# A change to a kernel

A Trainium2 kernel in Tile for eight cores. Each change is traced through the code before it is run; then its result is given, and at the end why.

## The inputs

From the reference program:

~~~python
kernel_name = 'mk_seq_preln_d1_jaxref_r8_a25577'
_drawn_inputs = setup_float32
def setup_float32(seed: int=0):
    np.random.seed(seed)
    _w = jnp.asarray
    def _L0_attn_setup():
        import jax, jax.numpy as jnp
        import numpy as np
        import math
        D_MODEL = 256
        N_HEADS = 16
        D_HEAD = 128
        BATCH = 2
        SEQ = 256
        key = jax.random.key(0)
        ks = jax.random.split(key, 5)
        std = 0.02
        x = jax.random.normal(ks[0], (BATCH, SEQ, D_MODEL), dtype=jnp.float32)
        W_Q = std * jax.random.normal(ks[1], (N_HEADS, D_HEAD, D_MODEL), dtype=jnp.float32)
        W_K = std * jax.random.normal(ks[2], (N_HEADS, D_HEAD, D_MODEL), dtype=jnp.float32)
        W_V = std * jax.random.normal(ks[3], (N_HEADS, D_HEAD, D_MODEL), dtype=jnp.float32)
        W_O = std * jax.random.normal(ks[4], (N_HEADS, D_MODEL, D_HEAD), dtype=jnp.float32)
        return {'x': x, 'W_Q': W_Q, 'W_K': W_K, 'W_V': W_V, 'W_O': W_O}
    _L0_attn_in = _L0_attn_setup()
    def _L0_ffn_setup():
        import jax, jax.numpy as jnp
        import numpy as np
        LN_EPS = 1e-05
        Q_EPS = 1e-05
        def ternary_quantize(w):
            scale = jnp.mean(jnp.abs(w))
            return jnp.clip(jnp.round(w / (scale + Q_EPS)), -1.0, 1.0)
        def layernorm(x, gamma, beta):
            mu = jnp.mean(x, axis=-1, keepdims=True)
            var = jnp.mean(jnp.square(x - mu), axis=-1, keepdims=True)
            return (x - mu) * jax.lax.rsqrt(var + LN_EPS) * gamma + beta
        key = jax.random.key(0)
        k_x, k_w = jax.random.split(key)
        B, S, D_IN, D_OUT = (4, 256, 256, 256)
        x = jax.random.normal(k_x, (B, S, D_IN), dtype=jnp.float32)
        std = np.sqrt(2.0 / D_OUT).astype(np.float32)
        weight = jax.random.normal(k_w, (D_OUT, D_IN), dtype=jnp.float32) * std
        bias = jnp.zeros((D_OUT,), dtype=jnp.float32)
        ln_gamma = jnp.ones((D_IN,), dtype=jnp.float32)
        ln_beta = jnp.zeros((D_IN,), dtype=jnp.float32)
        return {'x': x, 'weight': weight, 'bias': bias, 'ln_gamma': ln_gamma, 'ln_beta': ln_beta}
    _L0_ffn_in = _L0_ffn_setup()
    _d = {'L0_attn_x': _L0_attn_in['x'], 'L0_attn_W_Q': _L0_attn_in['W_Q'], 'L0_attn_W_K': _L0_attn_in['W_K'], 'L0_attn_W_V': _L0_attn_in['W_V'], 'L0_attn_W_O': _L0_attn_in['W_O'], 'L0_ffn_weight': _L0_ffn_in['weight'], 'L0_ffn_bias': _L0_ffn_in['bias'], 'L0_ffn_ln_gamma': _L0_ffn_in['ln_gamma'], 'L0_ffn_ln_beta': _L0_ffn_in['ln_beta']}
    _x0 = _d['L0_attn_x']
    _d['L0_attn_x'] = jax.random.normal(jax.random.fold_in(jax.random.key(0), 1), (2, 1024, 256), dtype=_x0.dtype)
    del _x0
    return _d
def setup_float32(seed=0):
    import zlib
    import numpy as np
    out = dict(_drawn_inputs(seed))
    spreads = {'L0_ffn_bias': (0.0, 0.8), 'L0_ffn_ln_gamma': (1.0, 0.2), 'L0_ffn_ln_beta': (0.0, 0.1)}
    factors = {'L0_attn_W_Q': 8.0, 'L0_attn_W_K': 8.0}
    for name, (base, spread) in spreads.items():
        noise = np.random.default_rng([zlib.crc32(name.encode()), seed]).standard_normal(out[name].shape)
        drawn = base * np.exp(spread * noise) if base else spread * noise
        out[name] = jnp.asarray(drawn.astype(out[name].dtype))
    for name, factor in factors.items():
        out[name] = (out[name] * factor).astype(out[name].dtype)
    return out
def setup_inputs():
    return {k: jnp.asarray(v).astype(jnp.bfloat16) for k, v in setup_float32(0).items()}
~~~

## The kernel

This version passes the check below.

~~~python
import concourse.bass as bass
import concourse.tile as tile
from concourse import mybir
from concourse.masks import make_identity
ACT = mybir.ActivationFunctionType
ALU = mybir.AluOpType
AX = mybir.AxisListType
ET = mybir.EngineType
BF = mybir.dt.bfloat16
F32 = mybir.dt.float32
SCALE = 128.0 ** -0.5
GROUPS = [list(range(8))]
VS = 130
CLAMP = 60.0
SAFE = (2.0 ** -64, 2.0 ** 85)
CH = {
    "H": (512, 512, [(0,), (1,), (2,), (3,), (4,), (5, 7), (6,)]),
    "M": (256, 256, [(0, 1), (2, 3)]),
    "L": (0, 256, [(0, 1)]),
}
class Op:
    def __init__(self, name, engs, deps, prio, fn, acq=None, rel=None, lat=200, ready=0.0):
        self.name, self.engs, self.deps, self.prio, self.fn = name, engs, [d for d in deps if d], prio, fn
        self.acq, self.rel, self.lat, self.ready = acq, rel, lat, ready
        self.done = None
WEIGHT = {"D": 1.3}
class Plan:
    def __init__(self, slots):
        self.ops, self.free = [], dict(slots)
    def op(self, *a, **k):
        o = Op(*a, **k)
        self.ops.append(o)
        return o
    def run(self):
        todo = sorted(self.ops, key=lambda o: o.prio)
        busy, events, t = {}, [], 0.0
        while todo:
            started = True
            while started:
                started = False
                for o in todo:
                    if o.ready > t or any(d.done is None or d.done > t for d in o.deps):
                        continue
                    if o.acq and self.free[o.acq] == 0:
                        continue
                    _, dur, e = min((max(t, busy.get(e, 0.0)) + d * WEIGHT.get(e, 1.0), d, e) for e, d in o.engs.items())
                    if busy.get(e, 0.0) > t:
                        continue
                    busy[e] = t + dur
                    o.done = t + dur + o.lat
                    if o.acq:
                        self.free[o.acq] -= 1
                    if o.rel:
                        events.append((o.done, o.rel))
                    o.fn(e)
                    todo.remove(o)
                    started = True
                    break
            later = [v for v in busy.values() if v > t] + [v for v, _ in events if v > t]
            later += [o.ready for o in todo if o.ready > t]
            later += [o.done for o in self.ops if o.done is not None and o.done > t]
            assert later or not todo, [o.name for o in todo]
            if not later:
                break
            t = min(later)
            for ev in [v for v in events if v[0] <= t]:
                self.free[ev[1]] += 1
                events.remove(ev)
        return t
def input_shard_spec():
    return {}
def kernel(tc, ins, outs):
    nc = tc.nc
    out = outs[0]
    pid = nc.partition_id()
    with tc.sbuf_pool(name="keep", bufs=1) as kp:
        flag = kp.tile([1, 1], mybir.dt.int32, name="flag")
        attend(tc, ins, out, pid, flag)
        unsafe = nc.values_load(flag[0:1, 0:1], min_val=0, max_val=64)
    with tc.If(unsafe != 0, preferred_fallthrough_block=False):
        exact(tc, ins, out)
def attend(tc, ins, out, pid, flag):
    nc = tc.nc
    x = ins["L0_attn_x"]
    wq, wk, wv, wo = (ins["L0_attn_" + n] for n in ("W_Q", "W_K", "W_V", "W_O"))
    wf = ins["L0_ffn_weight"]
    b = pid % 2
    g = pid // 2
    with (
        tc.sbuf_pool(name="const", bufs=1) as cp,
        tc.sbuf_pool(name="work", bufs=2) as wp,
        tc.sbuf_pool(name="pt", bufs=40) as pp,
        tc.psum_pool(name="ps_s", bufs=3) as pss,
        tc.psum_pool(name="ps_z", bufs=2) as psz,
        tc.psum_pool(name="ps_m", bufs=3) as psm,
        tc.manual_schedule(engines={ET.PE, ET.Activation, ET.DVE, ET.Pool, ET.SP}),
    ):
        nc.scalar.preload_act_table_set("natural_log_exp_and_others")
        xs = cp.tile([128, 8, 256], BF, name="xs")
        xr = x[:, :, :].rearrange("b (t p) d -> p (b t) d", p=128)
        def load_x(eng, i):
            eng.dma_start(out=xs[:, 2 * i:2 * i + 2, :], in_=xr[:, bass.ds(b * 8 + 2 * i, 2), :])
        wn = {n: cp.tile([128, 4, 256], BF, name="wn_" + n) for n in "kqv"}
        won = cp.tile([128, 4, 2, 128], BF, name="won")
        def load_w(eng, n, w):
            eng.dma_start(out=wn[n][:], in_=w[bass.ds(g * 4, 4), :, :].rearrange("h e d -> e h d"))
        load_x(nc.sync, 0)
        load_x(nc.scalar, 1)
        load_w(nc.sync, "k", wk)
        load_x(nc.scalar, 2)
        load_x(nc.sync, 3)
        load_w(nc.scalar, "q", wq)
        load_w(nc.sync, "v", wv)
        nc.sync.dma_start(out=won[:], in_=wo[bass.ds(g * 4, 4), :, :].rearrange("h (m p) e -> p h m e", p=128))
        wfn = cp.tile([128, 2, 256], BF, name="wfn")
        nc.sync.dma_start(out=wfn[:], in_=wf[:, :].rearrange("(m p) i -> p m i", p=128))
        gam = cp.tile([128, 2], BF, name="gam")
        bet = cp.tile([128, 2], BF, name="bet")
        bia = cp.tile([1, 256], BF, name="bia")
        nc.sync.dma_start(out=gam[:], in_=ins["L0_ffn_ln_gamma"][:].rearrange("(m p) -> p m", p=128))
        nc.sync.dma_start(out=bet[:], in_=ins["L0_ffn_ln_beta"][:].rearrange("(m p) -> p m", p=128))
        nc.sync.dma_start(out=bia[:], in_=ins["L0_ffn_bias"][:].unsqueeze(0))
        xown = {}
        for c, (t0, n, _) in CH.items():
            T = n // 8
            xown[c] = cp.tile([2 * T, 256], BF, name="xown" + c)
            for bb in range(2):
                nc.sync.dma_start(out=xown[c][bb * T:(bb + 1) * T, :], in_=x[bb, bass.ds(pid * T + t0, T), :])
        dum = cp.tile([128, 512], BF, name="dum")
        nc.vector.memset(dum[:], 0.0)
        eps = cp.tile([128, 1], F32, name="eps")
        nc.vector.memset(eps[:], 1e-5)
        ident = cp.tile([128, 128], BF, name="ident")
        make_identity(nc, ident[:])
        ones = cp.tile([128, 128], BF, name="ones")
        nc.gpsimd.memset(ones[:], 1.0)
        ones32 = cp.tile([128, 128], F32, name="ones32")
        nc.gpsimd.memset(ones32[:], 1.0)
        va = cp.tile([128, 8, 4, VS], BF, name="va")
        nc.gpsimd.memset(va[:, :, :, 128:129], 1.0)
        wT = {n: cp.tile([128, 2, 4, 128], BF, name="wT_" + n) for n in "kqv"}
        woT = cp.tile([128, 4, 2, 128], BF, name="woT")
        xnT = cp.tile([128, 2, 1024], BF, name="xnT")
        kT = cp.tile([128, 4, 1024], BF, name="kT")
        qT = cp.tile([128, 4, 1024], BF, name="qT")
        zT = cp.tile([128, 4, 1024], BF, name="zT")
        xoT = {c: cp.tile([128, 2, CH[c][1] // 4], BF, name="xoT" + c) for c in CH}
        send = {c: cp.tile([128, 8, 2, CH[c][1] // 8], BF, name="send" + c) for c in CH}
        recv = {c: cp.tile([128, 2, 8, CH[c][1] // 8], BF, name="recv" + c) for c in CH}
        every = {c: cp.tile([CH[c][1] // 4, 8, 258], BF, name="every" + c) for c in CH}
        wqT = cp.tile([128, 2, 256], BF, name="wqT")
        wgT = cp.tile([128, 2, 256], BF, name="wgT")
        bias_bc = cp.tile([128, 256], F32, name="bias_bc")
        nws_bc = cp.tile([128, 256], F32, name="nws_bc")
        thr = cp.tile([128, 2], F32, name="thr")
        rall = cp.tile([128, 4, 8], F32, name="rall")
        recips = []
        plan = Plan({"mm": 3, "s": 3, "z": 2})
        T = {}
        def mm(shape, dt=F32):
            return psm.tile(shape, dt, name="mm", tag="mm")
        def copy(e, o, i):
            (nc.vector.tensor_copy if e == "D" else nc.scalar.copy)(o, i)
        PC = 0.53
        def pe(name, cols, deps, prio, fn, acq=None, ready=0.0, n=1):
            return plan.op(name, {"P": cols * PC + 20}, deps, prio, lambda e: fn(), acq=acq, ready=ready, lat=215)
        def evac(name, cols, deps, prio, fn, rel="mm", two=False, only=None):
            d = {"D": (cols / (2 if two else 1) + 64) / 0.96, "A": (cols + 62) / 1.2}
            return plan.op(name, {k: v for k, v in d.items() if only is None or k in only}, deps, prio, fn,
                           rel=rel, lat=165)
        def dve(name, dur, deps, prio, fn, **k):
            return plan.op(name, {"D": dur}, deps, prio, lambda e: fn(), lat=150, **k)
        def act(name, dur, deps, prio, fn, **k):
            return plan.op(name, {"A": dur}, deps, prio, lambda e: fn(), lat=175, **k)
        def pool(name, dur, deps, prio, fn, **k):
            return plan.op(name, {"O": dur}, deps, prio, lambda e: fn(), lat=k.pop("lat", 150), **k)
        def dummies():
            for _ in range(2):
                d = mm([128, 512])
                for _ in range(4):
                    nc.tensor.matmul(d[:], dum[:, 0:128], dum[:], start=True, stop=True)
        pe("dummies", 6400, [], 0, dummies)
        def w_transpose(n, prio, ready):
            def f():
                T["w", n] = mm([128, 8, 128], BF)
                for d in range(2):
                    for h in range(4):
                        nc.tensor.transpose(T["w", n][:, d * 4 + h, :], wn[n][:, h, d * 128:(d + 1) * 128], ident[:])
            o = pe("wt" + n, 1100, [], prio, f, acq="mm", ready=ready)
            return evac("wte" + n, 1024, [o], prio + 1,
                        lambda e: copy(e, wT[n][:].rearrange("p d h e -> p (d h) e"), T["w", n][:]), two=True)
        def wo_transpose(prio, ready):
            def f():
                T["wo"] = mm([128, 8, 128], BF)
                for h in range(4):
                    for m in range(2):
                        nc.tensor.transpose(T["wo"][:, h * 2 + m, :], won[:, h, m, :], ident[:])
            o = pe("wto", 1100, [], prio, f, acq="mm", ready=ready)
            return evac("wtoe", 1024, [o], prio + 1, lambda e: copy(
                e, woT[:].rearrange("p h m e -> p (h m) e"), T["wo"][:]), two=True)
        mv = cp.tile([128, 8, 2], F32, name="mv")
        rs = cp.tile([128, 8], F32, name="rs")
        nb = cp.tile([128, 8], F32, name="nb")
        def ln_pair(i, prio, ready, other):
            st = wp.tile([128, 2, 6], F32, name="st", bufs=4)
            xn = wp.tile([128, 2, 256], BF, name="xn", bufs=4)
            t = slice(2 * i, 2 * i + 2)
            def f_ag():
                for j in range(2):
                    nc.vector.bn_aggr(mv[:, 2 * i + j, :], st[:, j, :])
            def f_xn(e, j):
                k = 2 * i + j
                if e == "A":
                    nc.scalar.activation(xn[:, j, :], xs[:, k, :], ACT.Identity, bias=nb[:, k:k + 1], scale=rs[:, k:k + 1])
                else:
                    (nc.vector if e == "D" else nc.gpsimd).tensor_scalar(
                        xn[:, j, :], xs[:, k, :], mv[:, k, 0:1], rs[:, k:k + 1], ALU.subtract, ALU.mult)
            a = [dve(f"st{i}{j}", 335, [], prio, lambda j=j: nc.vector.bn_stats(st[:, j, :], xs[:, 2 * i + j, :]),
                     ready=ready) for j in range(2)]
            a = dve(f"ag{i}", 150, a, prio, f_ag)
            a = act(f"ln{i}", 188, [a], prio - 9, lambda: nc.scalar.activation(rs[:, t], mv[:, t, 1], ACT.Ln, bias=eps[:]))
            a = act(f"ex{i}", 95, [a], prio - 9, lambda: nc.scalar.activation(rs[:, t], rs[:, t], ACT.Exp, scale=-0.5))
            c = a
            if other == "A":
                c = dve(f"nb{i}", 70, [a], prio - 9, lambda: nc.vector.scalar_tensor_tensor(
                    nb[:, 2 * i:2 * i + 1], mv[:, 2 * i, 0:1], -1.0, rs[:, 2 * i:2 * i + 1], ALU.mult, ALU.mult))
            x0 = plan.op(f"xn{i}0", {"A": 493} if other == "A" else {"O": 900}, [c], prio - 8, lambda e: f_xn(e, 0), lat=170)
            x1 = plan.op(f"xn{i}1", {"D": 256}, [a], prio - 8, lambda e: f_xn(e, 1), lat=150)
            def f_t():
                T["x", i] = mm([128, 2, 2, 128], BF)
                for j in (1, 0):
                    for d in range(2):
                        nc.tensor.transpose(T["x", i][:, d, j, :], xn[:, j, d * 128:(d + 1) * 128], ident[:])
            o = pe(f"xt{i}", 600, [x0, x1], prio - 9, f_t, acq="mm")
            return evac(f"xte{i}", 512, [o], prio - 9, lambda e: copy(
                e, xnT[:, :, i * 256:(i + 1) * 256].rearrange("p d (j t) -> p d j t", j=2), T["x", i][:]), two=True)
        def proj(n, h, hf, deps, prio):
            dst = kT if n == "k" else qT
            def f():
                T[n, h, hf] = mm([128, 512])
                for d in range(2):
                    nc.tensor.matmul(T[n, h, hf][:], wT[n][:, d, h, :], xnT[:, d, hf * 512:(hf + 1) * 512],
                                     start=(d == 0), stop=(d == 1))
            o = pe(f"proj{n}{h}{hf}", 1024, deps, prio, f, acq="mm")
            return evac(f"proje{n}{h}{hf}", 512, [o], prio,
                        lambda e: copy(e, dst[:, h, hf * 512:(hf + 1) * 512], T[n, h, hf][:]))
        def vproj(t, deps, prio):
            def f():
                T["v", t] = mm([128, 4, 128])
                for d in range(2):
                    nc.tensor.matmul(T["v", t][:].rearrange("p h e -> p (h e)"), xnT[:, d, t * 128:(t + 1) * 128],
                                     wT["v"][:, d, :, :].rearrange("p h e -> p (h e)"),
                                     start=(d == 0), stop=(d == 1))
            o = pe(f"v{t}", 1024, deps, prio, f, acq="mm")
            return evac(f"ve{t}", 512, [o], prio, lambda e: copy(e, va[:, t, :, 0:128], T["v", t][:]))
        loc, pdone = {}, {}
        def scores(h, c, i, deps, prio):
            t0, nq, groups = CH[c]
            ms = groups[i]
            cols, col, diag = [], 0, []
            for m in ms:
                q0 = max(t0, m * 128)
                cols.append((m, col, q0, t0 + nq - q0))
                if m * 128 >= t0:
                    diag.append(col)
                col += t0 + nq - q0
            def f():
                s = T["s", h, c, i] = pss.tile([128, 512], F32, name="s")
                p = T["p", h, c, i] = pp.tile([128, 768], BF, name="p")
                for m, co, q0, n in cols:
                    loc[h, c, m] = (p, co, q0)
                    nc.tensor.matmul(s[:, co:co + n], kT[:, h, m * 128:(m + 1) * 128],
                                     qT[:, h, q0:q0 + n], start=True, stop=True)
            sc = wp.tile([128, 512], F32, name="sc", bufs=6)
            def f_c():
                nc.vector.tensor_scalar(sc[:, 0:col], T["s", h, c, i][:, 0:col], CLAMP / SCALE, -CLAMP / SCALE,
                                        ALU.min, ALU.max)
            def f_e():
                nc.scalar.activation(T["p", h, c, i][:, 0:col], sc[:, 0:col], ACT.Exp, scale=SCALE)
            def f_m():
                p = T["p", h, c, i]
                k = len(diag)
                st = diag[1] - diag[0] if k > 1 else 128
                ap = p[:, diag[0]:diag[0] + k * st].rearrange("p (k n) -> p k n", k=k)[:, :, 0:128]
                nc.gpsimd.affine_select(ap, ap, pattern=[[0, k], [1, 128]], compare_op=ALU.is_ge,
                                        fill=0.0, base=0, channel_multiplier=-1)
            o = pe(f"s{h}{c}{i}", col, deps, prio, f, acq="s")
            o = plan.op(f"c{h}{c}{i}", {"D": (col + 64) / 0.96}, [o], prio, lambda e: f_c(), rel="s", lat=165)
            o = plan.op(f"e{h}{c}{i}", {"A": (col + 62) / 1.2}, [o], prio, lambda e: f_e(), lat=175)
            if diag:
                o = pool(f"m{h}{c}{i}", 350 if len(diag) > 1 else 245, [o], prio, f_m)
            for m in ms:
                pdone[h, c, m] = o
        def pv(h, c, jj, deps, prio):
            j0 = CH[c][0] // 128 + jj * 2
            def f():
                zp = T["z", h, c, jj] = psz.tile([128, 2, 256], F32, name="zp")
                for k in range(2):
                    j = j0 + k
                    for m in range(j + 1):
                        p, col, q0 = loc[h, c, m]
                        o = col + j * 128 - q0
                        nc.tensor.matmul(zp[:, k, 0:129], p[:, o:o + 128], va[:, m, h, 0:129],
                                         start=(m == 0), stop=(m == j))
            r = rall[:, h, j0:j0 + 2]
            z = wp.tile([128, 2, 128], BF, name="z", bufs=16)
            def f_z(e):
                zp = T["z", h, c, jj]
                if e == "D":
                    nc.vector.tensor_tensor(z[:], zp[:, :, 0:128], r.unsqueeze(2).to_broadcast([128, 2, 128]),
                                            ALU.mult)
                else:
                    for k in range(2):
                        nc.scalar.activation(z[:, k, :], zp[:, k, 0:128], ACT.Copy, scale=rall[:, h, j0 + k:j0 + k + 1])
            def f_t():
                pt = T["zt", h, c, jj] = mm([128, 256], BF)
                for k in range(2):
                    nc.tensor.transpose(pt[:, k * 128:(k + 1) * 128], z[:, k, :], ident[:])
            ms = range(j0 + 2)
            o = pe(f"pv{h}{c}{jj}", 131 * (2 * j0 + 3), deps + [pdone[h, c, m] for m in ms], prio, f, acq="z")
            rc = dve(f"rc{h}{c}{jj}", 77, [o], prio, lambda: nc.vector.reciprocal(r, T["z", h, c, jj][:, :, 128]))
            o = plan.op(f"zn{h}{c}{jj}", {"D": 335, "A": 520}, [rc], prio, f_z, rel="z", lat=170)
            o = pe(f"zt{h}{c}{jj}", 256, [o], prio - 1, f_t, acq="mm")
            t0 = CH[c][0] + jj * 256
            recips.append(rc)
            return evac(f"zte{h}{c}{jj}", 256, [o], prio - 1,
                        lambda e: copy(e, zT[:, h, t0:t0 + 256], T["zt", h, c, jj][:]), two=True)
        def oproj(c, m, zdeps, prio):
            t0, n, _ = CH[c]
            def part(hs):
                def f():
                    if hs[0] == 0:
                        T["o", c, m] = mm([128, 8, n // 8])
                    for h in hs:
                        nc.tensor.matmul(T["o", c, m][:].rearrange("p s t -> p (s t)"), woT[:, h, m, :],
                                         zT[:, h, t0:t0 + n], start=(h == 0), stop=(h == 3))
                return f
            groups = [(0, 1, 2, 3)] if c == "H" else [(0, 1, 2), (3,)]
            o = None
            for gr in groups:
                o = pe(f"o{c}{m}{gr[0]}", n * len(gr), [o] + [d for h in gr for d in zdeps[h]], prio, part(gr),
                       acq="mm" if gr[0] == 0 else None)
            return evac(f"oe{c}{m}", n, [o], prio, lambda e: copy(e, send[c][:, :, m, :], T["o", c, m][:]))
        def ffn_prep(prio, ready):
            wab = wp.tile([128, 1], F32, name="wab", bufs=1)
            up = wp.tile([128, 512], BF, name="up", bufs=1)
            dn = wp.tile([128, 512], BF, name="dn", bufs=1)
            gamf = wp.tile([128, 2], F32, name="gamf", bufs=1)
            betb = wp.tile([128, 2, 128], BF, name="betb", bufs=1)
            a = dve("wab", 602, [], prio, lambda: nc.vector.tensor_reduce(
                wab[:], wfn[:].rearrange("p m i -> p (m i)"), AX.X, ALU.add, apply_absolute_value=True), ready=ready)
            def f1():
                T["f1"] = mm([128, 1])
                nc.tensor.matmul(T["f1"][:], ones32[:], wab[:], start=True, stop=True)
            a = pe("f1", 200, [a], prio, f1, acq="mm")
            def thr_():
                nc.vector.tensor_scalar(thr[:, 0:1], T["f1"][:], 0.5 / 65536, 0.5e-5, ALU.mult, ALU.add)
                nc.vector.tensor_scalar(thr[:, 1:2], T["f1"][:], -0.5 / 65536, -0.5e-5, ALU.mult, ALU.add)
            a = dve("thr", 140, [a], prio, thr_, rel="mm")
            def f2():
                T["f2"] = mm([128, 2, 2, 128], BF)
                for i in range(2):
                    for m in range(2):
                        nc.tensor.transpose(T["f2"][:, i, m, :], wfn[:, m, i * 128:(i + 1) * 128], ident[:])
            t = pe("f2", 600, [a], prio, f2, acq="mm")
            def tern():
                pf = T["f2"][:].rearrange("p i m o -> p (i m o)")
                nc.vector.tensor_scalar(up[:], pf, thr[:, 0:1], None, ALU.is_gt)
                nc.vector.tensor_scalar(dn[:], pf, thr[:, 1:2], None, ALU.is_lt)
            a = dve("tern", 800, [t], prio, tern, rel="mm")
            a = pool("wqT", 1217, [a], prio, lambda: nc.gpsimd.tensor_tensor(
                wqT[:].rearrange("p i o -> p (i o)"), up[:], dn[:], ALU.subtract))
            k = pool("gamf", 125, [], prio, lambda: nc.gpsimd.tensor_copy(gamf[:], gam[:]), ready=ready + 500)
            w = [pool(f"wg{i}", 894, [a, k], prio, lambda i=i: nc.gpsimd.tensor_scalar(
                wgT[:, i, :], wqT[:, i, :], gamf[:, i:i + 1], None, ALU.mult)) for i in range(2)]
            k = pool("betb", 340, [], prio, lambda: nc.gpsimd.tensor_copy(
                betb[:], bet[:].unsqueeze(2).to_broadcast([128, 2, 128])), ready=ready + 1000)
            def f3():
                psb = T["f3"] = mm([128, 2, 256])
                for i in range(2):
                    nc.tensor.matmul(psb[:, 0, :], betb[:, i, :], wqT[:, i, :], start=(i == 0), stop=False)
                nc.tensor.matmul(psb[:, 0, :], ones[0:1, :], bia[:], start=False, stop=True)
                for i in range(2):
                    nc.tensor.matmul(psb[:, 1, :], ones[:], wgT[:, i, :], start=(i == 0), stop=(i == 1))
            a = pe("f3", 1500, [k] + w, prio, f3, acq="mm")
            a1 = dve("bias", 330, [a], prio, lambda: nc.vector.tensor_copy(bias_bc[:], T["f3"][:, 0, :]))
            a2 = dve("nws", 330, [a, a1], prio, lambda: nc.vector.tensor_scalar(
                nws_bc[:], T["f3"][:, 1, :], -1.0, None, ALU.mult), rel="mm")
            return [a1, a2] + w
        def xown_transpose(c, prio, ready):
            n = CH[c][1] // 4
            def f():
                T["xo", c] = mm([128, 2, n], BF)
                for m in range(2):
                    nc.tensor.transpose(T["xo", c][:, m, :], xown[c][:, m * 128:(m + 1) * 128], ident[0:n, 0:n])
            o = pe("xo" + c, 2 * n + 250, [], prio, f, acq="mm", ready=ready)
            return evac("xoe" + c, 2 * n, [o], prio, lambda e: copy(e, xoT[c][:], T["xo", c][:]), two=True)
        def exchange1(c, deps, prio):
            def f():
                with tc.collective(replica_groups=GROUPS, shared_outs=[recv[c][:]], sems=1, stream="a" + c) as cc:
                    (s,) = cc.sems
                    inc = cc.remote_dma_broadcast_einops(recv[c][:], send[c][:], remote_sem=s,
                                                         rearrange="R P S m t -> S P m R t")
                    cc.wait_inc(s, inc, acquire=[recv[c][:]])
            return pool("x1" + c, 100, deps, prio, f, lat=2500)
        def row_flags(y, n, prio):
            ext = wp.tile([128, 2], F32, name="ext", bufs=1)
            bad = wp.tile([128, 2], F32, name="badrow", bufs=1)
            def f_a():
                rr = rall[:].rearrange("p h j -> p (h j)")
                nc.vector.tensor_reduce(ext[:, 0:1], rr, AX.X, ALU.max)
                nc.vector.tensor_reduce(ext[:, 1:2], rr, AX.X, ALU.min)
            def f_b():
                nc.vector.tensor_scalar(bad[:, 0:1], ext[:, 0:1], 1.0 / SAFE[0], None, ALU.is_gt)
                nc.vector.tensor_scalar(bad[:, 1:2], ext[:, 1:2], 1.0 / SAFE[1], None, ALU.is_lt)
            def f_p():
                T["rf"] = mm([n, 2])
                nc.tensor.matmul(T["rf"][:], ones32[:, 0:n], bad[:], start=True, stop=True)
            a = dve("ext", 200, recips, prio + 2, f_a)
            a = dve("badrow", 150, [a], prio + 2, f_b)
            a = pe("rf", 100, [a], prio + 2, f_p, acq="mm")
            return dve("rfe", 80, [a], prio + 2, lambda: nc.vector.tensor_scalar(
                y[:, 256:258], T["rf"][:], 1.0, None, ALU.min), rel="mm")
        def f_bad():
            T["bad"] = mm([1, 16])
            nc.tensor.matmul(T["bad"][:], ones[0:64, 0:1], every["L"][:, :, 256:258], start=True, stop=True)
        def tail(c, deps, prio):
            n = CH[c][1] // 4
            rv = recv[c][:].rearrange("p m (g b) t -> p g m (b t)", b=2)
            slots = [xoT[c][:]] + [rv[:, gg] for gg in range(4)]
            def f_px():
                px = T["px", c] = psz.tile([n, 2, 128], F32, name="zp")
                for m in range(2):
                    for k, sl in enumerate(slots):
                        nc.tensor.matmul(px[:, m, :], sl[:, m], ident[:], start=(k == 0), stop=(k == 4))
            def f_py():
                py = T["py", c] = mm([n, 256])
                for m in range(2):
                    for k, sl in enumerate(slots):
                        nc.tensor.matmul(py[:], sl[:, m], wgT[:, m, :], start=(m + k == 0), stop=(m == 1 and k == 4))
            st = wp.tile([n, 6], F32, name="st2" + c)
            mv = wp.tile([n, 2], F32, name="mv2" + c)
            rs = wp.tile([n, 1], F32, name="rs2" + c)
            rb = wp.tile([n, 256], F32, name="rb" + c)
            t = wp.tile([n, 256], F32, name="t" + c)
            y = wp.tile([n, 258], BF, name="y" + c)
            flat = lambda: T["px", c][:].rearrange("p m o -> p (m o)")
            a = pe("px" + c, 1400, deps, prio, f_px, acq="z")
            k = pe("py" + c, 2600, deps, prio + 1, f_py, acq="mm")
            s1 = dve("bn" + c, 335, [a], prio, lambda: nc.vector.bn_stats(st[:], flat()))
            s2 = dve("ba" + c, 75, [s1], prio, lambda: nc.vector.bn_aggr(mv[:], st[:]))
            l1 = act("ln" + c, 188, [s2], prio, lambda: nc.scalar.activation(
                rs[:], mv[:, 1:2], ACT.Ln, bias=eps[0:n, :]))
            l2 = act("ex" + c, 95, [l1], prio, lambda: nc.scalar.activation(rs[:], rs[:], ACT.Exp, scale=-0.5))
            d = dve("rb" + c, 335, [a], prio + 1, lambda: nc.vector.tensor_tensor(
                rb[:], flat(), bias_bc[0:n, :], ALU.add), rel="z")
            e = dve("t" + c, 395, [k, s2], prio, lambda: nc.vector.scalar_tensor_tensor(
                t[:], nws_bc[0:n, :], mv[:, 0:1], T["py", c][:], ALU.mult, ALU.add), rel="mm")
            f = dve("y" + c, 395, [e, d, l2], prio, lambda: nc.vector.scalar_tensor_tensor(
                y[:, 0:256], t[:], rs[:], rb[:], ALU.mult, ALU.add))
            m = row_flags(y, n, prio) if c == "L" else pool("y0" + c, 100, [], prio, lambda: nc.gpsimd.memset(y[:, 256:258], 0.0))
            def f_x():
                t0, nn, _ = CH[c]
                tt = nn // 8
                with tc.collective(replica_groups=GROUPS, shared_outs=[every[c][:]], sems=1, stream="g" + c) as cc:
                    (s,) = cc.sems
                    inc = cc.remote_dma_broadcast_einops(every[c][:], y[:], remote_sem=s, repeat="R p f -> S p R f")
                    cc.wait_inc(s, inc, acquire=[every[c][:]])
            o = pool("x2" + c, 100, [f, m], prio, f_x, lat=2800)
            def f_s(bb):
                t0, nn, _ = CH[c]
                tt = nn // 8
                eng = nc.sync if bb == 0 or c != "L" else nc.scalar
                eng.dma_start(out=out[bb, t0:t0 + nn, :].rearrange("(s t) f -> t s f", t=tt),
                              in_=every[c][bb * tt:(bb + 1) * tt, :, 0:256])
            if c == "L":
                checks.append(pe("bad", 60, [o], prio, f_bad, acq="mm"))
            for bb in range(2):
                plan.op(f"st{c}{bb}", {"A" if bb and c == "L" else "SP": 400}, [o], prio, lambda e, bb=bb: f_s(bb))
        R0 = 3600.0
        kx = [ln_pair(i, 10 + i, (3550, 4000, 5250, 5650)[i], "AAOO"[i]) for i in range(4)]
        wk_e = w_transpose("k", 14, 4900)
        wq_e = w_transpose("q", 30, 6450)
        wv_e = w_transpose("v", 31, 7250)
        K = {(0, 0): proj("k", 0, 0, [wk_e] + kx[:2], 32)}
        K[0, 1] = proj("k", 0, 1, [wk_e] + kx[2:], 33)
        Q = {(0, 1): proj("q", 0, 1, [wq_e] + kx[2:], 34)}
        kdep = lambda h, c, i: [Q[h, 1 if c == "H" else 0]] + [K[h, hf] for hf in {m // 4 for m in CH[c][2][i]}]
        ve = [vproj(t, [wv_e, kx[t // 2]], 140 + t) for t in range(8)]
        wo_e = wo_transpose(360, 15000)
        Z = {}
        for h in range(4):
            base = 100 * (h + 1)
            for i in range(7):
                scores(h, "H", i, kdep(h, "H", i), base + i)
            if h < 3:
                for hf in range(2):
                    K[h + 1, hf] = proj("k", h + 1, hf, [wk_e] + kx[2 * hf:2 * hf + 2], base + 30 + hf)
                Q[h + 1, 1] = proj("q", h + 1, 1, [wq_e] + kx[2:], base + 32)
            for jj in range(2):
                Z[h, "H", jj] = pv(h, "H", jj, ve[:6 + 2 * jj], base + 50 + 2 * jj)
            Q[h, 0] = proj("q", h, 0, [wq_e] + kx[:2], base + 60)
        fp = ffn_prep(290, 16000)
        xo = {c: xown_transpose(c, 390, 18000) for c in CH}
        for h in range(4):
            for c, base in (("M", 500), ("L", 600)):
                for i in range(len(CH[c][2])):
                    scores(h, c, i, kdep(h, c, i), base + 10 * h + i)
                Z[h, c, 0] = pv(h, c, 0, ve[:4 if c == "M" else 2], base + 10 * h + 5)
        checks = []
        for c, prio in (("H", 470), ("M", 570), ("L", 670)):
            zd = {h: [Z[h, c, jj] for jj in range(2 if c == "H" else 1)] for h in range(4)}
            oe = [oproj(c, m, zd, prio + m) for m in range(2)]
            xe = exchange1(c, oe, prio)
            tail(c, [xe, xo[c]] + fp, prio + 110 if c != "L" else prio)
        dve("flag", 80, checks, 700, lambda: nc.vector.tensor_reduce(flag[:], T["bad"][:], AX.X, ALU.max))
        plan.run()
def exact(tc, ins, out):
    nc = tc.nc
    x = ins["L0_attn_x"]
    with (
        tc.sbuf_pool(name="xc", bufs=1) as cp,
        tc.sbuf_pool(name="xw", bufs=2) as wp,
        tc.psum_pool(name="xps", bufs=2) as pss,
        tc.psum_pool(name="xpt", bufs=2) as pst,
        tc.psum_pool(name="xpm", bufs=2) as psm,
    ):
        ident = cp.tile([128, 128], BF, name="xident")
        make_identity(nc, ident[:])
        eps = cp.tile([128, 1], F32, name="xeps")
        nc.vector.memset(eps[:], 1e-5)
        ones = cp.tile([128, 128], F32, name="xones")
        nc.vector.memset(ones[:], 1.0)
        one = cp.tile([1, 128], BF, name="xone")
        nc.vector.memset(one[:], 1.0)
        acc = cp.tile([128, 16, 256], F32, name="xacc")
        xnT = cp.tile([128, 2, 2048], BF, name="xxnT")
        def normalise(src, dst):
            st = wp.tile([128, 6], F32, name="xst")
            mv = wp.tile([128, 2], F32, name="xmv")
            rs = wp.tile([128, 1], F32, name="xrs")
            nc.vector.bn_stats(st[:], src)
            nc.vector.bn_aggr(mv[:], st[:])
            nc.scalar.activation(rs[:], mv[:, 1:2], ACT.Ln, bias=eps[:])
            nc.scalar.activation(rs[:], rs[:], ACT.Exp, scale=-0.5)
            nc.vector.tensor_scalar(dst, src, mv[:, 0:1], rs[:], ALU.subtract, ALU.mult)
        def transposed(dst, srcs):
            pt = pst.tile([128, len(srcs), 128], BF, name="xpt")
            for k, sc in enumerate(srcs):
                nc.tensor.transpose(pt[:, k, :], sc, ident[:])
            nc.vector.tensor_copy(dst, pt[:])
        xs = cp.tile([128, 16, 256], BF, name="xxs")
        nc.sync.dma_start(out=xs[:], in_=x[:, :, :].rearrange("b (t p) d -> p (b t) d", p=128))
        for t in range(16):
            nc.vector.tensor_copy(acc[:, t, :], xs[:, t, :])
            xn = wp.tile([128, 2, 128], BF, name="xxn")
            normalise(xs[:, t, :], xn[:].rearrange("p a c -> p (a c)"))
            transposed(xnT[:, :, t * 128:(t + 1) * 128], [xn[:, 0, :], xn[:, 1, :]])
        with tc.For_i(0, 16) as h:
            w = wp.tile([128, 3, 256], BF, name="xwq")
            for i, n in enumerate("KQV"):
                nc.sync.dma_start(out=w[:, i:i + 1, :],
                                  in_=ins["L0_attn_W_" + n][bass.ds(h, 1), :, :].rearrange("h e d -> e h d"))
            wo = wp.tile([128, 2, 128], BF, name="xwo")
            nc.sync.dma_start(out=wo[:], in_=ins["L0_attn_W_O"][bass.ds(h, 1), :, :].rearrange(
                "h (m p) e -> p (h m) e", p=128))
            wT = wp.tile([128, 3, 2, 128], BF, name="xwT")
            for i in range(3):
                transposed(wT[:, i], [w[:, i, 0:128], w[:, i, 128:256]])
            woT = wp.tile([128, 2, 128], BF, name="xwoT")
            transposed(woT[:], [wo[:, 0, :], wo[:, 1, :]])
            for b in range(2):
                kq = wp.tile([128, 2, 1024], BF, name="xkq")
                for i in range(2):
                    for f in range(2):
                        pm = psm.tile([128, 512], F32, name="xpm")
                        for d in range(2):
                            c0 = b * 1024 + f * 512
                            nc.tensor.matmul(pm[:], wT[:, i, d, :], xnT[:, d, c0:c0 + 512], start=(d == 0), stop=(d == 1))
                        nc.vector.tensor_copy(kq[:, i, f * 512:(f + 1) * 512], pm[:])
                v = wp.tile([128, 8, 128], BF, name="xv")
                for t in range(8):
                    pm = psm.tile([128, 512], F32, name="xpm")
                    for d in range(2):
                        c0 = b * 1024 + t * 128
                        nc.tensor.matmul(pm[:, 0:128], xnT[:, d, c0:c0 + 128], wT[:, 2, d, :], start=(d == 0), stop=(d == 1))
                    nc.vector.tensor_copy(v[:, t, :], pm[:, 0:128])
                for j in range(8):
                    n = (j + 1) * 128
                    ps = pss.tile([128, 1024], F32, name="xs")
                    for c0 in range(0, n, 512):
                        c1 = min(n, c0 + 512)
                        nc.tensor.matmul(ps[:, c0:c1], kq[:, 1, j * 128:n], kq[:, 0, c0:c1], start=True, stop=True)
                    s = wp.tile([128, 1024], F32, name="xsm")
                    nc.vector.tensor_scalar(s[:, 0:n], ps[:, 0:n], SCALE, None, ALU.mult)
                    nc.gpsimd.affine_select(s[:, n - 128:n], s[:, n - 128:n], pattern=[[-1, 128]], compare_op=ALU.is_ge,
                                            fill=-1e9, base=0, channel_multiplier=1)
                    mx = wp.tile([128, 1], F32, name="xmx")
                    nc.vector.tensor_reduce(mx[:], s[:, 0:n], AX.X, ALU.max)
                    nc.vector.tensor_scalar(mx[:], mx[:], -1.0, None, ALU.mult)
                    p = wp.tile([128, 1024], BF, name="xp")
                    l = wp.tile([128, 1], F32, name="xl")
                    nc.scalar.activation(p[:, 0:n], s[:, 0:n], ACT.Exp, bias=mx[:], accum_out=l[:])
                    nc.vector.reciprocal(l[:], l[:])
                    pT = wp.tile([128, 8, 128], BF, name="xpT")
                    transposed(pT[:, 0:j + 1], [p[:, m * 128:(m + 1) * 128] for m in range(j + 1)])
                    pm = psm.tile([128, 512], F32, name="xpm")
                    for m in range(j + 1):
                        nc.tensor.matmul(pm[:, 0:128], pT[:, m, :], v[:, m, :], start=(m == 0), stop=(m == j))
                    z = wp.tile([128, 128], BF, name="xz")
                    nc.vector.tensor_scalar(z[:], pm[:, 0:128], l[:], None, ALU.mult)
                    zT = wp.tile([128, 1, 128], BF, name="xzT")
                    transposed(zT[:], [z[:]])
                    pm = psm.tile([128, 512], F32, name="xpm")
                    nc.tensor.matmul(pm[:, 0:256], zT[:, 0, :], woT[:].rearrange("p m e -> p (m e)"), start=True, stop=True)
                    nc.vector.tensor_tensor(acc[:, b * 8 + j, :], acc[:, b * 8 + j, :], pm[:, 0:256], ALU.add)
        wfn = wp.tile([128, 2, 256], BF, name="xwfn")
        nc.sync.dma_start(out=wfn[:], in_=ins["L0_ffn_weight"][:, :].rearrange("(m p) i -> p m i", p=128))
        gam = wp.tile([128, 2], BF, name="xgam")
        bet = wp.tile([128, 2], BF, name="xbet")
        gamf = wp.tile([128, 2], F32, name="xgamf")
        betf = wp.tile([128, 2], F32, name="xbetf")
        bia = wp.tile([1, 256], BF, name="xbia")
        nc.sync.dma_start(out=gam[:], in_=ins["L0_ffn_ln_gamma"][:].rearrange("(m p) -> p m", p=128))
        nc.sync.dma_start(out=bet[:], in_=ins["L0_ffn_ln_beta"][:].rearrange("(m p) -> p m", p=128))
        nc.sync.dma_start(out=bia[:], in_=ins["L0_ffn_bias"][:].unsqueeze(0))
        nc.vector.tensor_copy(gamf[:], gam[:])
        nc.vector.tensor_copy(betf[:], bet[:])
        wab = wp.tile([128, 1], F32, name="xwab")
        nc.vector.tensor_reduce(wab[:], wfn[:].rearrange("p m i -> p (m i)"), AX.X, ALU.add, apply_absolute_value=True)
        pm = psm.tile([128, 512], F32, name="xpm")
        nc.tensor.matmul(pm[:, 0:1], ones[:], wab[:], start=True, stop=True)
        thr = wp.tile([128, 2], F32, name="xthr")
        nc.vector.tensor_scalar(thr[:, 0:1], pm[:, 0:1], 0.5 / 65536, 0.5e-5, ALU.mult, ALU.add)
        nc.vector.tensor_scalar(thr[:, 1:2], pm[:, 0:1], -0.5 / 65536, -0.5e-5, ALU.mult, ALU.add)
        up = wp.tile([128, 2, 256], BF, name="xup")
        dn = wp.tile([128, 2, 256], BF, name="xdn")
        nc.vector.tensor_scalar(up[:], wfn[:], thr[:, 0:1], None, ALU.is_gt)
        nc.vector.tensor_scalar(dn[:], wfn[:], thr[:, 1:2], None, ALU.is_lt)
        nc.vector.tensor_tensor(up[:], up[:], dn[:], ALU.subtract)
        wqT = wp.tile([128, 2, 2, 128], BF, name="xwqT")
        for i in range(2):
            transposed(wqT[:, i], [up[:, m, i * 128:(i + 1) * 128] for m in range(2)])
        for t in range(16):
            xn = wp.tile([128, 2, 128], BF, name="xxn")
            normalise(acc[:, t, :], xn[:].rearrange("p a c -> p (a c)"))
            pt = pst.tile([128, 2, 128], BF, name="xpt")
            yT = wp.tile([128, 2, 128], BF, name="xyT")
            for i in range(2):
                nc.tensor.transpose(pt[:, i, :], xn[:, i, :], ident[:])
                nc.vector.tensor_scalar(yT[:, i, :], pt[:, i, :], gamf[:, i:i + 1], betf[:, i:i + 1], ALU.mult, ALU.add)
            pm = psm.tile([128, 512], F32, name="xpm")
            for i in range(2):
                nc.tensor.matmul(pm[:, 0:256], yT[:, i, :], wqT[:, i].rearrange("p m o -> p (m o)"),
                                 start=(i == 0), stop=False)
            nc.tensor.matmul(pm[:, 0:256], one[:], bia[:], start=False, stop=True)
            y = wp.tile([128, 256], BF, name="xy")
            nc.vector.tensor_tensor(y[:], acc[:, t, :], pm[:, 0:256], ALU.add)
            nc.sync.dma_start(out=out[t // 8, (t % 8) * 128:(t % 8 + 1) * 128, :], in_=y[:])
~~~

## The check

Each version is built for the chip and then run in the instruction-level simulator with its race detector on. The run must end, and the outputs must be finite and agree with the reference within bounds. A version can fail by a data race, a semaphore race, a deadlock, NaN or inf, wrong values, a read of memory that it has not written, or a refusal by the build. The simulator fills memory that was never written with NaN and refuses most reads of bytes that still belong to an earlier tile. Tile gives a tile its slot at its first write; tiles of one tag take their slots in the order in which the code first writes them, while other ready work may be reordered; a deadlock over slots is found when the kernel is built.

## Change 1, to the kernel above

~~~diff
--- before.py
+++ after.py
@@ -179,6 +179,10 @@
                 d = mm([128, 512])
                 for _ in range(4):
                     nc.tensor.matmul(d[:], dum[:, 0:128], dum[:], start=True, stop=True)
+        def warm():
+            d = psz.tile([128, 512], F32, name="zp")
+            for _ in range(9):
+                nc.tensor.matmul(d[:], dum[:, 0:128], dum[:], start=True, stop=True)
         pe("dummies", 6400, [], 0, dummies)
         def w_transpose(n, prio, ready):
             def f():
@@ -242,7 +246,7 @@
                     nc.tensor.matmul(T[n, h, hf][:], wT[n][:, d, h, :], xnT[:, d, hf * 512:(hf + 1) * 512],
                                      start=(d == 0), stop=(d == 1))
             o = pe(f"proj{n}{h}{hf}", 1024, deps, prio, f, acq="mm")
-            return evac(f"proje{n}{h}{hf}", 512, [o], prio,
+            return evac(f"proje{n}{h}{hf}", 512, [o], min(prio, 35 + h),
                         lambda e: copy(e, dst[:, h, hf * 512:(hf + 1) * 512], T[n, h, hf][:]))
         def vproj(t, deps, prio):
             def f():
@@ -252,7 +256,7 @@
                                      wT["v"][:, d, :, :].rearrange("p h e -> p (h e)"),
                                      start=(d == 0), stop=(d == 1))
             o = pe(f"v{t}", 1024, deps, prio, f, acq="mm")
-            return evac(f"ve{t}", 512, [o], prio, lambda e: copy(e, va[:, t, :, 0:128], T["v", t][:]))
+            return evac(f"ve{t}", 512, [o], 50, lambda e: copy(e, va[:, t, :, 0:128], T["v", t][:]))
         loc, pdone = {}, {}
         def scores(h, c, i, deps, prio):
             t0, nq, groups = CH[c]
@@ -318,12 +322,12 @@
                     nc.tensor.transpose(pt[:, k * 128:(k + 1) * 128], z[:, k, :], ident[:])
             ms = range(j0 + 2)
             o = pe(f"pv{h}{c}{jj}", 131 * (2 * j0 + 3), deps + [pdone[h, c, m] for m in ms], prio, f, acq="z")
-            rc = dve(f"rc{h}{c}{jj}", 77, [o], prio, lambda: nc.vector.reciprocal(r, T["z", h, c, jj][:, :, 128]))
-            o = plan.op(f"zn{h}{c}{jj}", {"D": 335, "A": 520}, [rc], prio, f_z, rel="z", lat=170)
-            o = pe(f"zt{h}{c}{jj}", 256, [o], prio - 1, f_t, acq="mm")
+            rc = dve(f"rc{h}{c}{jj}", 77, [o], 51, lambda: nc.vector.reciprocal(r, T["z", h, c, jj][:, :, 128]))
+            o = plan.op(f"zn{h}{c}{jj}", {"D": 335, "A": 520}, [rc], 51, f_z, rel="z", lat=170)
+            o = pe(f"zt{h}{c}{jj}", 256, [o], 52, f_t, acq="mm")
             t0 = CH[c][0] + jj * 256
             recips.append(rc)
-            return evac(f"zte{h}{c}{jj}", 256, [o], prio - 1,
+            return evac(f"zte{h}{c}{jj}", 256, [o], 52,
                         lambda e: copy(e, zT[:, h, t0:t0 + 256], T["zt", h, c, jj][:]), two=True)
         def oproj(c, m, zdeps, prio):
             t0, n, _ = CH[c]
@@ -340,7 +344,7 @@
             for gr in groups:
                 o = pe(f"o{c}{m}{gr[0]}", n * len(gr), [o] + [d for h in gr for d in zdeps[h]], prio, part(gr),
                        acq="mm" if gr[0] == 0 else None)
-            return evac(f"oe{c}{m}", n, [o], prio, lambda e: copy(e, send[c][:, :, m, :], T["o", c, m][:]))
+            return evac(f"oe{c}{m}", n, [o], 53, lambda e: copy(e, send[c][:, :, m, :], T["o", c, m][:]))
         def ffn_prep(prio, ready):
             wab = wp.tile([128, 1], F32, name="wab", bufs=1)
             up = wp.tile([128, 512], BF, name="up", bufs=1)
@@ -428,16 +432,27 @@
             n = CH[c][1] // 4
             rv = recv[c][:].rearrange("p m (g b) t -> p g m (b t)", b=2)
             slots = [xoT[c][:]] + [rv[:, gg] for gg in range(4)]
+            if c != "L":
+                part = [wp.tile([128, 2, n], F32, name=f"part{k}" + c, bufs=1) for k in range(3)]
+                x1T = wp.tile([128, 2, n], BF, name="x1T" + c, bufs=1)
+                def add(o, i0, i1):
+                    return lambda: nc.gpsimd.tensor_tensor(o[:], i0, i1, ALU.add)
+                s0 = pool("sum0" + c, 5 * n, deps, prio, add(part[0], slots[0], slots[1]))
+                s1 = pool("sum1" + c, 5 * n, deps, prio, add(part[1], slots[2], slots[3]))
+                s2 = pool("sum2" + c, 5 * n, [s0], prio, add(part[2], part[0][:], slots[4]))
+                s3 = pool("sum3" + c, 5 * n, [s1, s2], prio, add(x1T, part[2][:], part[1][:]))
+                slots, deps = [x1T[:]], deps + [s3]
+            ns = len(slots) - 1
             def f_px():
                 px = T["px", c] = psz.tile([n, 2, 128], F32, name="zp")
                 for m in range(2):
                     for k, sl in enumerate(slots):
-                        nc.tensor.matmul(px[:, m, :], sl[:, m], ident[:], start=(k == 0), stop=(k == 4))
+                        nc.tensor.matmul(px[:, m, :], sl[:, m], ident[:], start=(k == 0), stop=(k == ns))
             def f_py():
                 py = T["py", c] = mm([n, 256])
                 for m in range(2):
                     for k, sl in enumerate(slots):
-                        nc.tensor.matmul(py[:], sl[:, m], wgT[:, m, :], start=(m + k == 0), stop=(m == 1 and k == 4))
+                        nc.tensor.matmul(py[:], sl[:, m], wgT[:, m, :], start=(m + k == 0), stop=(m == 1 and k == ns))
             st = wp.tile([n, 6], F32, name="st2" + c)
             mv = wp.tile([n, 2], F32, name="mv2" + c)
             rs = wp.tile([n, 1], F32, name="rs2" + c)
@@ -445,8 +460,8 @@
             t = wp.tile([n, 256], F32, name="t" + c)
             y = wp.tile([n, 258], BF, name="y" + c)
             flat = lambda: T["px", c][:].rearrange("p m o -> p (m o)")
-            a = pe("px" + c, 1400, deps, prio, f_px, acq="z")
-            k = pe("py" + c, 2600, deps, prio + 1, f_py, acq="mm")
+            a = pe("px" + c, 256 * ns + 300, deps, prio, f_px, acq="z")
+            k = pe("py" + c, 512 * ns + 550, deps, prio + 1, f_py, acq="mm")
             s1 = dve("bn" + c, 335, [a], prio, lambda: nc.vector.bn_stats(st[:], flat()))
             s2 = dve("ba" + c, 75, [s1], prio, lambda: nc.vector.bn_aggr(mv[:], st[:]))
             l1 = act("ln" + c, 188, [s2], prio, lambda: nc.scalar.activation(
@@ -490,29 +505,31 @@
         wo_e = wo_transpose(360, 15000)
         Z = {}
         for h in range(4):
-            base = 100 * (h + 1)
+            if h:
+                for hf in range(2):
+                    K[h, hf] = proj("k", h, hf, [wk_e] + kx[2 * hf:2 * hf + 2], 90 + 10 * h + hf)
+                Q[h, 1] = proj("q", h, 1, [wq_e] + kx[2:], 92 + 10 * h)
             for i in range(7):
-                scores(h, "H", i, kdep(h, "H", i), base + i)
-            if h < 3:
-                for hf in range(2):
-                    K[h + 1, hf] = proj("k", h + 1, hf, [wk_e] + kx[2 * hf:2 * hf + 2], base + 30 + hf)
-                Q[h + 1, 1] = proj("q", h + 1, 1, [wq_e] + kx[2:], base + 32)
+                scores(h, "H", i, kdep(h, "H", i), 95 + 10 * h)
             for jj in range(2):
-                Z[h, "H", jj] = pv(h, "H", jj, ve[:6 + 2 * jj], base + 50 + 2 * jj)
-            Q[h, 0] = proj("q", h, 0, [wq_e] + kx[:2], base + 60)
+                Z[h, "H", jj] = pv(h, "H", jj, ve[:6 + 2 * jj], 300 + 10 * h + 2 * jj)
+        for h in range(4):
+            Q[h, 0] = proj("q", h, 0, [wq_e] + kx[:2], 135 + h)
         fp = ffn_prep(290, 16000)
         xo = {c: xown_transpose(c, 390, 18000) for c in CH}
         for h in range(4):
-            for c, base in (("M", 500), ("L", 600)):
+            for c, base in (("M", 150), ("L", 200)):
                 for i in range(len(CH[c][2])):
                     scores(h, c, i, kdep(h, c, i), base + 10 * h + i)
-                Z[h, c, 0] = pv(h, c, 0, ve[:4 if c == "M" else 2], base + 10 * h + 5)
+                Z[h, c, 0] = pv(h, c, 0, ve[:4 if c == "M" else 2], base + 200 + 10 * h + 5)
         checks = []
-        for c, prio in (("H", 470), ("M", 570), ("L", 670)):
+        for c, prio in (("H", 340), ("M", 390), ("L", 445)):
             zd = {h: [Z[h, c, jj] for jj in range(2 if c == "H" else 1)] for h in range(4)}
             oe = [oproj(c, m, zd, prio + m) for m in range(2)]
             xe = exchange1(c, oe, prio)
-            tail(c, [xe, xo[c]] + fp, prio + 110 if c != "L" else prio)
+            if c == "L":
+                pe("warm", 4608, [oe[1]], 54, warm, acq="z")
+            tail(c, [xe, xo[c]] + fp, 600 if c != "L" else 54)
         dve("flag", 80, checks, 700, lambda: nc.vector.tensor_reduce(flag[:], T["bad"][:], AX.X, ALU.max))
         plan.run()
 def exact(tc, ins, out):
~~~

### Trace

1. The diff in order.
 - New `warm()`: a `[128, 512]` F32 tile named "zp" from `psz`, nine matmuls on `dum`.
 - `proj` evacuation priority becomes `min(prio, 35 + h)`; `vproj` evacuation becomes 50.
 - `pv`: `rc` and `zn` get 51, `zt` and its evacuation 52; `oproj` evacuation gets 53.
 - `tail`, H and M only: tiles `part0..2`, F32, and `x1T`, BF, all `[128, 2, n]`, four GpSimd adds, `slots = [x1T[:]]`, and `ns` replaces the constant 4.
 - PE durations for `px` and `py` follow `ns`.
 - The driver is reordered: scores at 95 + 10h, `pv` at 300 and above, `Q[h, 0]` in its own loop, M and L scores at 150 and 200, projections out at 340, 390 and 445, `warm` before the L tail, tails at 600 or 54.

2. `warm`. Does the extra tile need a ninth bank? The pools hold 3 `s`, 2 `zp` and 3 `mm`, which is 8 banks. The tile is 512 × 4 = 2048 B, one bank, under the same name "zp" as `pv` and `px`, so no slot is added. `dum` is filled by `nc.vector.memset(dum[:], 0.0)`. Each matmul has `start=True`, so nothing accumulates, and nobody reads the result.

3. `warm` has `acq="z"` and no `rel`. Does the plan run dry? `free["z"]` drops permanently from 2 to 1. `warm` depends on `oe[1]` of L, so the L `pv`s are finished. Remaining users are `px` for H, M and L and any late `pv`; `rb` releases the first kind and `zn` the second. With one slot each still finishes in turn, and the real tile frees after its own matmuls.

4. The `p` tiles. Deferring `pv` to 300 lets more of them live at once. H makes 7 × 4 = 28, M 2 × 4 = 8, L 1 × 4 = 4: 40 in all, against `bufs=40`. Every tile has its own slot. The `z` tiles number 4 × (2 + 1 + 1) = 16 against `bufs=16`.

5. The `mm` slots. M and L use groups `(0, 1, 2)` and `(3,)`, so `oM0` and `oM1` can hold two of the three slots while head 3 still needs a slot for `zt`. Could `oL0` take the third? It needs L heads 0 to 2, whose `pv` priorities are 405, 415 and 425; `pv` of M head 3 is 385, and its scores (180, 181) precede those of L (200 and above). Its `zt` at 52 precedes `oL0` at 445 on PE. The cycle is not reached by these numbers. For L itself, `oL0` and `oL1` leave one slot, whose other users evacuate without waiting on head 3.

6. `sc` has `bufs=6`, untracked by the plan, and evacuations now outrank the exponentials at 95. Can the clamps run seven ahead? A 512-column clamp costs (576 / 0.96) × 1.3 = 780 on DVE; its exponential costs 478 on ACT. One 512-column projection evacuation is also 478 on ACT, with DVE chosen whenever it finishes earlier. The lag grows slowly and is shared between engines; the plan's exact timeline cannot be formed by hand, so some possibility stays open, weaker than a certain fault.

7. Dependencies after reordering. `kdep` reads `Q[h, 1]` for H; for h = 0 it is set before the loop, for h = 1 to 3 at the top of the trip, along with `K[h, 0]` and `K[h, 1]`. `Q[h, 0]` is filled for all four heads before the M and L loop. No key is missing. `loc[h, c, m]` is written in the scores' `f`, which `pv` follows through `pdone`; `pv` for L uses m = 0 and 1, the group `(0, 1)`; `pv` for M uses m = 0 to 3, both M groups; H uses 0 to 7.

8. The GpSimd adds. For H, T = 64 and n = 128; for M, T = 32 and n = 64. `xoT[c]` is `[128, 2, n]`; `rv[:, gg]` is m by (b t) with 2T = n columns, b outermost, the same order as `xown`'s rows `bb * T`. The shapes agree. All operands lie in SBUF, none in PSUM, so GpSimd may use them; the Trainium skill's GPSIMD page allows elementwise work there, only slowly.

9. Order among the adds: `s0` and `s1` depend on `xe` and `xo`; `s2` on `s0`; `s3` on both. Each output is written before it is read, and Tile adds the semaphores. The GPSIMD page's warning about a different core's partitions does not apply: every add keeps the same partitions. The sum of five terms covers slots 0+1, 2+3, then 4, so nothing is dropped. The names `s1` and `s2` are rebound later for `bn` and `ba`, after `deps + [s3]` was taken; harmless.

10. The matmul consuming the sum. `x1T = wp.tile([128, 2, n], BF, ...)` becomes the only slot. For H, k = 0 and ns = 0, so `f_px` issues, for m = 0 and 1, `nc.tensor.matmul(px[:, m, :], sl[:, m], ident[:], ...)` with stationary BF `[128, 128]` and moving `ident`, BF. Flags are `start=True, stop=True`; those are sound. `f_py` pairs BF `sl[:, m]` with `wgT[:, m, :]`, BF `[128, 256]`.

11. Would an F32 stationary operand with a BF moving operand be legal? The old slots were all BF: `xoT`, `recv`, `ident`, `wgT`. Every F32 matmul operand is paired with F32: `ones32` with `wab`, `ones32[:, 0:n]` with `bad`, `ones` (F32) with `wab` in `exact`; BF `bia` goes with BF `ones` or `xone`. The kernel keeps a second ones matrix solely in F32 for that pairing. The Trainium skill's TensorE page treats FP32 weights as a separate weight path, excluded from fast load, but does not state a mixing rule. fp32 weights are also loaded by the matmul itself, as its own form. A pairing of the two forms in one instruction is therefore an operand combination with no instance in the working code.

12. Weighing. Slots, banks, flags and sums close; the `sc` lag is only possible. A mixed F32 and BF matmul in a tail would be present on every schedule and would be met while the instruction is built, before any simulated run. Forecast: a refusal by the build at the `px` or `py` matmul of the H or M tail, with a remaining chance that mixed operands are accepted.

Verdict before the run: the build refuses it (chance of passing: 14 in 100).

### Result

The version deadlocked.

~~~text
concourse.bass_interp.DeadlockException: Deadlock detected!
Tile sc_240 (needed by I-648, InstTensorScalarPtr from kernel.py::280) is waiting for a slot of tag 'sc' (without tag= or offset=, a tile's tag is its name) of pool 'work' (bufs=6); all of that tag's slots are held by sc_232, sc_235, sc_236, sc_237, sc_238, sc_239.
Tile s_658 (needed by I-660, InstMatmult from kernel.py::276) is waiting for a slot of tag 's' (without tag= or offset=, a tile's tag is its name) of pool 'ps_s' (bufs=3); all of that tag's slots are held by s_624, s_630, s_651.
If the tiles on a line above must be live at the same time, raise bufs= for their tag or give some of them another tag.
Core 0, ins I-650, InstTensorScalarPtr from kernel.py::280 deadlocked waiting for instruction I-648, InstTensorScalarPtr from kernel.py::280 to start in instruction I-650
Core 0, ins I-656, InstTensorScalarPtr from kernel.py::361 deadlocked waiting for instruction I-650, InstTensorScalarPtr from kernel.py::280 to start in instruction I-656
Core 0, ins I-657, InstTensorScalarPtr from kernel.py::362 deadlocked waiting for instruction I-656, InstTensorScalarPtr from kernel.py::361 to start in instruction I-657
Core 0, ins I-661, InstMatmult from kernel.py::276 deadlocked waiting for instruction I-660, InstMatmult from kernel.py::276 to start in instruction I-661
Core 0, ins I-663, InstReciprocal from kernel.py::325 deadlocked waiting for instruction I-657, InstTensorScalarPtr from kernel.py::362 to start in instruction I-663
Core 0, ins I-664, InstTensorScalarPtr from kernel.py::280 deadlocked waiting for instruction I-663, InstReciprocal from kernel.py::325 to start in instruction I-664
Core 0, ins I-664, InstTensorScalarPtr from kernel.py::280 deadlocked waiting for instruction I-650, InstTensorScalarPtr from kernel.py::280 to start in instruction I-664
[cut]
~~~

## Trying a fix

Step 6 left this open and the verdict went elsewhere. Clamp I-648 needs `sc_240`, while `sc_232` and `sc_235` to `sc_239` hold all six slots of tag 'sc'. An `sc` tile is written by the clamp on DVE and freed by its exponential on ACT, but `Plan` counts only "mm", "s" and "z", so it may emit a seventh clamp before any exponential that would free a slot. The change puts evacuations at 35 + h and 50 to 53, ahead of exponentials at 95 and above, so ACT can fall behind. The lines for `s_658`, I-650 and I-656 likely follow from the stalled DVE queue; the message is cut. A repair must place a freeing exponential before each further clamp. Counting `sc` in the plan does so whatever the lag; a larger `bufs` only moves the limit.

~~~diff
--- before.py
+++ after.py
@@ -156,5 +156,5 @@
         rall = cp.tile([128, 4, 8], F32, name="rall")
         recips = []
-        plan = Plan({"mm": 3, "s": 3, "z": 2})
+        plan = Plan({"mm": 3, "s": 3, "z": 2, "sc": 6})
         T = {}
         def mm(shape, dt=F32):
@@ -290,6 +290,6 @@
                                         fill=0.0, base=0, channel_multiplier=-1)
             o = pe(f"s{h}{c}{i}", col, deps, prio, f, acq="s")
-            o = plan.op(f"c{h}{c}{i}", {"D": (col + 64) / 0.96}, [o], prio, lambda e: f_c(), rel="s", lat=165)
-            o = plan.op(f"e{h}{c}{i}", {"A": (col + 62) / 1.2}, [o], prio, lambda e: f_e(), lat=175)
+            o = plan.op(f"c{h}{c}{i}", {"D": (col + 64) / 0.96}, [o], prio, lambda e: f_c(), acq="sc", rel="s", lat=165)
+            o = plan.op(f"e{h}{c}{i}", {"A": (col + 62) / 1.2}, [o], prio, lambda e: f_e(), rel="sc", lat=175)
             if diag:
                 o = pool(f"m{h}{c}{i}", 350 if len(diag) > 1 else 245, [o], prio, f_m)
~~~

A clamp is now emitted only with a counted `sc` slot free, so the exponential that frees it already stands earlier in ACT's order. That exponential needs only its own clamp, so the count itself closes no cycle, and no memory is added. The altered order might expose an `mm` cycle between `oproj` and head 3, which seems unlikely. The larger risk is a fault hidden behind the deadlock. Chance of passing: 60 in 100.

The patched version passed the check.

The run confirms that counting `sc` cures the fault for the check; it was not run on a chip. Clamps give up part of their lead over exponentials, and no part of the change is undone. "A repair must" and "only moves the limit" leave out a slot for each of the 40 clamps, with which none would wait for an exponential; but 40 slots of 2048 B do not fit in SBUF beside this kernel's other tiles. The printed lines show who holds the six `sc` slots and that the DVE queue stands behind I-648, but not what keeps the freeing exponentials on ACT from running. That end of the cycle is in the cut lines.

## Why change 1 failed

The rule is that the order of a hand-made plan must let the last readers that free a rotating tag's slots run before a writer that needs one. A count in the plan ensures it, as do one slot per tile or dependencies that bound the writers' lead. It comes from the code and the message. Before the change no count protected `sc`; H exponentials of head 0 at 100 + i outranked `vproj` evacuations at 140 + t and the next head's projections at 130 to 132, which likely kept ACT close behind.

On a chip. The build stops while the instructions are being ordered, so no program exists and nothing reaches a chip.

The trace in hindsight. Step 6 asked the right question and left it: "The lag grows slowly ... weaker than a certain fault". It had 478 for an evacuation on ACT and 478 for the exponential, but never added them. Together they make about 957. Its 780 for the clamp was also wrong: `run` adds the unweighted `dur` to `busy`, and the weight 1.3 only serves to choose the engine, so the plan charges the clamp 600. The exponentials therefore fall behind whenever ACT takes one such evacuation per clamp. `rel="s"` on the clamp, with no `acq` for `sc`, shows that nothing bounds the lead.

Step 12 was wrong to leave `sc` as a mere possibility, and it forecast a refusal over an F32 and BF pairing that this change does not contain: `x1T` is BF. The patched version still has the BF `x1T` against BF `ident` and `wgT`, and the build accepts it. Step 5's `mm` worry did not come about in the patched version, which keeps those priorities.

To carry over. When a change reorders priorities in a hand-made engine plan, list every rotating tile tag with fewer slots than tiles, and check that the plan counts its slots or that dependencies bound how far its writers can lead. Otherwise only the plan's timing bounds it, so compare the load on the engines of its writer and last reader, as the plan charges it, including the newly favoured work.
